# Letting the shared-expert units run across the boundaries of the routed-expert phase: pending down products, buffer zones and PSUM rings

A Trainium2 kernel in raw Bass, reviewed for correctness before it was run.

## The reference

~~~python
import numpy as np
import jax
import jax.numpy as jnp
def _softmax(x, axis=-1):
    return jax.nn.softmax(x, axis=axis)
def _gelu(x):
    return jax.nn.gelu(x, approximate=True)
def _silu(x):
    return jax.nn.silu(x)
def _sigmoid(x):
    return jax.nn.sigmoid(x)
def _layernorm(x, axis=-1, eps=1e-05):
    m = jnp.mean(x, axis=axis, keepdims=True)
    v = jnp.var(x, axis=axis, keepdims=True)
    return (x - m) / jnp.sqrt(v + eps)
def _scatter_add(tgt, idx, src, axis=0):
    return tgt.at[idx].add(src)
def _segment_sum(src, seg, n):
    return jax.ops.segment_sum(src, seg, n)
kernel_name = 'mk_macaron_d1_jaxref_r8_869317'
def setup_inputs(seed: int=0):
    np.random.seed(seed)
    _w = jnp.asarray
    def _L0_attn_setup():
        import math
        import jax, jax.numpy as jnp
        import numpy as np
        B, L, HID = (2, 256, 256)
        H = 16
        D = HID // H
        EPS = 1e-06
        ROPE_BASE = 10000.0
        BETA_MIN, BETA_MAX = (0.8, 0.9995)
        def _rope_cache(seq_len, dim):
            half = dim // 2
            inv_freq = 1.0 / ROPE_BASE ** (jnp.arange(half, dtype=jnp.float32) / float(half))
            t = jnp.arange(seq_len, dtype=jnp.float32)
            freqs = t[:, None] * inv_freq[None, :]
            return (jnp.cos(freqs), jnp.sin(freqs))
        def _apply_rope(x, cos, sin):
            half = x.shape[-1] // 2
            xe, xo = (x[..., :half], x[..., half:])
            c = cos[None, None]
            s = sin[None, None]
            return jnp.concatenate([xe * c - xo * s, xe * s + xo * c], axis=-1)
        def _deltanet(x, Wq, Wk, Wv, Wg, bg, Wo, bo):
            Bb, Ll, _ = x.shape
            split = lambda t: t.reshape(Bb, Ll, H, D).transpose(0, 2, 1, 3)
            q = split(x @ Wq)
            k = split(x @ Wk)
            v = split(x @ Wv)
            cos, sin = _rope_cache(Ll, D)
            q = _apply_rope(q, cos, sin)
            k = _apply_rope(k, cos, sin)
            beta = jax.nn.sigmoid(x @ Wg + bg)
            beta = jnp.clip(beta, BETA_MIN, BETA_MAX).transpose(0, 2, 1)
            phi_q = jax.nn.elu(q) + 1.0
            phi_k = jax.nn.elu(k) + 1.0
            pq = phi_q.transpose(2, 0, 1, 3)
            pk = phi_k.transpose(2, 0, 1, 3)
            vt = v.transpose(2, 0, 1, 3)
            bt = beta.transpose(2, 0, 1)
            S0 = jnp.zeros((Bb, H, D, D), jnp.float32)
            z0 = jnp.zeros((Bb, H, D), jnp.float32)
            def step(carry, inp):
                S, z = carry
                pq_t, pk_t, v_t, b_t = inp
                S = S * b_t[..., None, None] + pk_t[..., :, None] * v_t[..., None, :]
                z = z * b_t[..., None] + pk_t
                numer = jnp.einsum('bhd,bhde->bhe', pq_t, S)
                denom = jnp.sum(pq_t * z, axis=-1, keepdims=True) + EPS
                return ((S, z), numer / denom)
            (_, _), y = jax.lax.scan(step, (S0, z0), (pq, pk, vt, bt))
            y = y.transpose(1, 0, 2, 3).reshape(Bb, Ll, HID)
            return y @ Wo + bo
        key = jax.random.key(seed)
        ks = jax.random.split(key, 6)
        sc = 1.0 / math.sqrt(HID)
        return {'x': jax.random.normal(ks[0], (B, L, HID), jnp.float32), 'Wq': jax.random.normal(ks[1], (HID, HID), jnp.float32) * sc, 'Wk': jax.random.normal(ks[2], (HID, HID), jnp.float32) * sc, 'Wv': jax.random.normal(ks[3], (HID, HID), jnp.float32) * sc, 'Wg': jax.random.normal(ks[4], (HID, H), jnp.float32) * sc, 'bg': jnp.full((H,), math.log(0.98 / (1.0 - 0.98)), jnp.float32), 'Wo': jax.random.normal(ks[5], (HID, HID), jnp.float32) * sc, 'bo': jnp.zeros((HID,), jnp.float32)}
    _L0_attn_in = _L0_attn_setup()
    def _L0_ffn_setup():
        import jax, jax.numpy as jnp
        import numpy as np
        B, L, D = (2, 128, 256)
        E, K = (8, 2)
        H, HS = (176, 352)
        key = jax.random.key(seed)
        ks = jax.random.split(key, 9)
        s = 0.02
        return {'x': jax.random.normal(ks[0], (B, L, D), dtype=jnp.float32), 'gate_w': jax.random.normal(ks[1], (E, D), dtype=jnp.float32) * s, 'w_gate': jax.random.normal(ks[2], (E, D, H), dtype=jnp.float32) * s, 'w_up': jax.random.normal(ks[3], (E, D, H), dtype=jnp.float32) * s, 'w_down': jax.random.normal(ks[4], (E, H, D), dtype=jnp.float32) * s, 'shgate_w': jax.random.normal(ks[5], (D,), dtype=jnp.float32) * s, 'shw_gate': jax.random.normal(ks[6], (D, HS), dtype=jnp.float32) * s, 'shw_up': jax.random.normal(ks[7], (D, HS), dtype=jnp.float32) * s, 'shw_down': jax.random.normal(ks[8], (HS, D), dtype=jnp.float32) * s}
    _L0_ffn_in = _L0_ffn_setup()
    _d = {'L0_attn_x': _L0_attn_in['x'], 'L0_attn_Wq': _L0_attn_in['Wq'], 'L0_attn_Wk': _L0_attn_in['Wk'], 'L0_attn_Wv': _L0_attn_in['Wv'], 'L0_attn_Wg': _L0_attn_in['Wg'], 'L0_attn_bg': _L0_attn_in['bg'], 'L0_attn_Wo': _L0_attn_in['Wo'], 'L0_attn_bo': _L0_attn_in['bo'], 'L0_ffn_gate_w': _L0_ffn_in['gate_w'], 'L0_ffn_w_gate': _L0_ffn_in['w_gate'], 'L0_ffn_w_up': _L0_ffn_in['w_up'], 'L0_ffn_w_down': _L0_ffn_in['w_down'], 'L0_ffn_shgate_w': _L0_ffn_in['shgate_w'], 'L0_ffn_shw_gate': _L0_ffn_in['shw_gate'], 'L0_ffn_shw_up': _L0_ffn_in['shw_up'], 'L0_ffn_shw_down': _L0_ffn_in['shw_down']}
    _x0 = _d['L0_attn_x']
    _d['L0_attn_x'] = jax.random.normal(jax.random.fold_in(jax.random.key(seed), 1), (4, 1024, 256), dtype=_x0.dtype)
    del _x0
    return _d
def reference(L0_attn_x, L0_attn_Wq, L0_attn_Wk, L0_attn_Wv, L0_attn_Wg, L0_attn_bg, L0_attn_Wo, L0_attn_bo, L0_ffn_gate_w, L0_ffn_w_gate, L0_ffn_w_up, L0_ffn_w_down, L0_ffn_shgate_w, L0_ffn_shw_gate, L0_ffn_shw_up, L0_ffn_shw_down):
    def _L0_attn_ref(x, Wq, Wk, Wv, Wg, bg, Wo, bo):
        import math
        import jax, jax.numpy as jnp
        import numpy as np
        B, L, HID = (2, 256, 256)
        H = 16
        D = HID // H
        EPS = 1e-06
        ROPE_BASE = 10000.0
        BETA_MIN, BETA_MAX = (0.8, 0.9995)
        def _rope_cache(seq_len, dim):
            half = dim // 2
            inv_freq = 1.0 / ROPE_BASE ** (jnp.arange(half, dtype=jnp.float32) / float(half))
            t = jnp.arange(seq_len, dtype=jnp.float32)
            freqs = t[:, None] * inv_freq[None, :]
            return (jnp.cos(freqs), jnp.sin(freqs))
        def _apply_rope(x, cos, sin):
            half = x.shape[-1] // 2
            xe, xo = (x[..., :half], x[..., half:])
            c = cos[None, None]
            s = sin[None, None]
            return jnp.concatenate([xe * c - xo * s, xe * s + xo * c], axis=-1)
        def _deltanet(x, Wq, Wk, Wv, Wg, bg, Wo, bo):
            Bb, Ll, _ = x.shape
            split = lambda t: t.reshape(Bb, Ll, H, D).transpose(0, 2, 1, 3)
            q = split(x @ Wq)
            k = split(x @ Wk)
            v = split(x @ Wv)
            cos, sin = _rope_cache(Ll, D)
            q = _apply_rope(q, cos, sin)
            k = _apply_rope(k, cos, sin)
            beta = jax.nn.sigmoid(x @ Wg + bg)
            beta = jnp.clip(beta, BETA_MIN, BETA_MAX).transpose(0, 2, 1)
            phi_q = jax.nn.elu(q) + 1.0
            phi_k = jax.nn.elu(k) + 1.0
            pq = phi_q.transpose(2, 0, 1, 3)
            pk = phi_k.transpose(2, 0, 1, 3)
            vt = v.transpose(2, 0, 1, 3)
            bt = beta.transpose(2, 0, 1)
            S0 = jnp.zeros((Bb, H, D, D), jnp.float32)
            z0 = jnp.zeros((Bb, H, D), jnp.float32)
            def step(carry, inp):
                S, z = carry
                pq_t, pk_t, v_t, b_t = inp
                S = S * b_t[..., None, None] + pk_t[..., :, None] * v_t[..., None, :]
                z = z * b_t[..., None] + pk_t
                numer = jnp.einsum('bhd,bhde->bhe', pq_t, S)
                denom = jnp.sum(pq_t * z, axis=-1, keepdims=True) + EPS
                return ((S, z), numer / denom)
            (_, _), y = jax.lax.scan(step, (S0, z0), (pq, pk, vt, bt))
            y = y.transpose(1, 0, 2, 3).reshape(Bb, Ll, HID)
            return y @ Wo + bo
        return _deltanet(x, Wq, Wk, Wv, Wg, bg, Wo, bo)
    def _L0_ffn_ref(x, gate_w, w_gate, w_up, w_down, shgate_w, shw_gate, shw_up, shw_down):
        import jax, jax.numpy as jnp
        import numpy as np
        B, L, D = (2, 128, 256)
        E, K = (8, 2)
        H, HS = (176, 352)
        b, l, d = x.shape
        xf = x.reshape(-1, d)
        logits = jnp.einsum('td,ed->te', xf.astype(jnp.float32), gate_w)
        probs = jax.nn.softmax(logits.astype(jnp.float32), axis=-1)
        weights, indices = jax.lax.top_k(probs, K)
        weights = (weights / weights.sum(-1, keepdims=True)).astype(x.dtype)
        onehot = jax.nn.one_hot(indices, E, dtype=x.dtype)
        combine = jnp.einsum('tk,tke->te', weights, onehot)
        g = jnp.einsum('td,edh->teh', xf, w_gate)
        u = jnp.einsum('td,edh->teh', xf, w_up)
        h = jax.nn.silu(g) * u
        out = jnp.einsum('teh,ehd,te->td', h.astype(jnp.float32), w_down.astype(jnp.float32), combine.astype(jnp.float32))
        sgate = jax.nn.sigmoid(xf @ shgate_w)[:, None]
        sh = jax.nn.silu(xf @ shw_gate) * (xf @ shw_up) @ shw_down
        out = out + (sgate * sh).astype(jnp.float32)
        return out.astype(x.dtype).reshape(b, l, d)
    x = L0_attn_x
    x = x + 0.5 * _L0_ffn_ref(_layernorm(x, axis=-1), L0_ffn_gate_w, L0_ffn_w_gate, L0_ffn_w_up, L0_ffn_w_down, L0_ffn_shgate_w, L0_ffn_shw_gate, L0_ffn_shw_up, L0_ffn_shw_down)
    x = x + _L0_attn_ref(_layernorm(x, axis=-1), L0_attn_Wq, L0_attn_Wk, L0_attn_Wv, L0_attn_Wg, L0_attn_bg, L0_attn_Wo, L0_attn_bo)
    x = x + 0.5 * _L0_ffn_ref(_layernorm(x, axis=-1), L0_ffn_gate_w, L0_ffn_w_gate, L0_ffn_w_up, L0_ffn_w_down, L0_ffn_shgate_w, L0_ffn_shw_gate, L0_ffn_shw_up, L0_ffn_shw_down)
    return x
_drawn_inputs = setup_inputs
def setup_inputs(seed=0):
    import zlib
    import numpy as np
    out = dict(_drawn_inputs(seed))
    spreads = {'L0_attn_bg': (3.891820192337036, 0.2), 'L0_attn_bo': (0.0, 0.1)}
    factors = {'L0_attn_Wq': 3.128,
     'L0_attn_Wg': 2.952,
     'L0_ffn_gate_w': 6.897,
     'L0_ffn_w_gate': 6.031,
     'L0_ffn_w_up': 5.977,
     'L0_ffn_w_down': 5.959,
     'L0_ffn_shgate_w': 8.0,
     'L0_ffn_shw_gate': 5.836,
     'L0_ffn_shw_up': 5.763,
     'L0_ffn_shw_down': 5.757}
    for name, (base, spread) in spreads.items():
        noise = np.random.default_rng([zlib.crc32(name.encode()), seed]).standard_normal(out[name].shape)
        drawn = base * np.exp(spread * noise) if base else spread * noise
        out[name] = jnp.asarray(drawn.astype(out[name].dtype))
    for name, factor in factors.items():
        out[name] = (out[name] * factor).astype(out[name].dtype)
    return out
~~~

## The kernel before

This version passed the check below.

Parts that the change does not touch are left out, as marked.

~~~python
import concourse.bass as bass
from concourse import mybir
from collections import namedtuple
from contextlib import ExitStack
import numpy as np
F32 = mybir.dt.float32
F32R = mybir.dt.float32r
U32 = mybir.dt.uint32
I32 = mybir.dt.int32
ALU = mybir.AluOpType
ACT = mybir.ActivationFunctionType
AX = mybir.AxisListType
B, L, D = 4, 1024, 256
HEADS, DH = 16, 16
E, HE, HS = 8, 176, 352
P = 128
KD = D // P
GT = 4
GN = GT * P
NT = B * L // P
NG = NT // GT
CB = L // P
NR = E + 2
VW = DH + 2
VP = 32
NATURAL = [8 * a + 2 * b + o for a in range(2) for o in range(2) for b in range(4)]
QKV = 3 * D
LN_EPS, DEN_EPS = 1e-5, 1e-6
BETA_MIN, BETA_MAX = 0.8, 0.9995
SLOTS = 2 * NT + E - 1
ROWS = B * L
ES = ROWS + P
RW = D + 4
PADS = 2 * E - 1
HALF = GN // 2
HJ = (P, P, HS - 2 * P)
REST = HE - P
DUP = 64
ROUND = 12582912.0
C_ID = 0
C_IOTA = C_ID + P
C_HALF = C_IOTA + P
C_FIRST = C_HALF + GT
C_CAUSAL = C_FIRST
C_ONES = C_CAUSAL + P
C_ROPE = C_ONES + P
C_PAR = C_ROPE + CB * 16
C_TOK = C_PAR + 2
C_OWN = C_TOK + NT + PADS
C_EXP = C_OWN + GT
C_ROW = C_EXP + 2 * P
C_SEG = C_ROW + E
C_PAIR = C_SEG + E * GT
C_ALL = C_PAIR + 16
# ... lines 55 to 85 left out
Use = namedtuple("Use", "bank n full")
Norm = namedtuple("Norm", "kind g f slot before xn used")
RINGS = {"feed": dict(T=(0, 1, 2), GU=(3, 4, 5), PY=(6, 7)),
         "experts": dict(T=(0, 1, 2, 3, 4), G=(5, 6, 7)),
         "attend": dict(T=(5, 6, 7), O=(4,), R=(4,), W=(0,), D=(1,))}
WHEN = dict(scores=0.0, mask=0.15, select=0.3, turn_copy=-0.55, back=1.25, attend=1.35, proj=-1.65, rope=-1.55, v_copy=-1.2,
            rope_sum=-1.3, turn=-0.6, values=0.5, ocopy=0.7, wo_turn=1.72, wo_copy=1.75, state=0.76, phi_exp=-1.1, state_sum=0.85, state_scale=0.9, state_wide=1.5,
            wo=1.95, phi=-0.8, wo_add=1.98, tile_stats=-8.1, tile_stats2=2.85, sum=-12.5, bias=-1.1,
            stats=-5.1, power=-5.05, scale=-4.7, xt=-4.15, xt_copy=-4.1, xt_low=-4.05, beta=-2.7, beta_tanh=-2.6, beta_decay=-2.5, decay=-1.9, decay_read=-1.85)
WHEN2 = dict(stats=5.9, power=5.95, scale=6.3, xt=6.75, xt_copy=6.8, xt_low=6.85, gap=0.05, rout=7.6, rout_copy=7.65, rturn=7.75, top=7.8, top_tanh=7.9, rank=8.75, place=8.95, scatter=9.9, every=1.0)
FEED = dict(split=-1.2, split_every=0.17, stats=-3.0, power=-2.95, scale=-2.6, half=0.1, xt=-2.0, xt_copy=-1.95, xt_low=-1.9, gap=0.15, rout=-1.5, rout_copy=-1.48, rturn=-1.45, top=-1.4, top_tanh=-1.3,
            rank=-1.0, place=-0.9, scatter=-0.8, every=0.2, unit=0.0, unit_every=0.155, table=0.2, ends=0.3, slots=0.6, blank=-1.6, fixed=1.0, low_dve=5.0)
RAMP = (6, 7)
UNITS = dict(fill=-9.5, fill_every=0.6, after=33.5, after_every=0.35)
AFTER_UNITS = 14
LAG = 3
SLOT_OF = ((0, 1, 2, 0, 4, 3, 1, 2), (0, 2, 1, 3, 4, 2, 0, 5))
ROUTE_SLOT = 5
MB = 2
AWAY = 3
A_SLOT = (0, 2)
EARLY, LATE = (0, 1, 7, 2), (3, 4, 5, 6)
def getr(table, key):
    return table.setdefault(key, [])
class Plan:
    def __init__(self):
        self.steps, self.at, self.norms = [], {}, []
        self.uses, self.fulls = [0] * 8, [0] * 8
        self.turn = {}
        self.phase = "feed"
        self.slot_last = {}
        self.scored = 0
        self.units, self.units_by, self.low, self.low_on = 0, {}, [], "pool"
        self.pending, self.unit_key, self.rs, self.xn_turn, self.xn_last = [], [], {}, {}, {}
        self.stage()
    def take(self, key, kind="T"):
        ring = RINGS[self.phase][kind]
        k = self.turn.get((self.phase, kind), 0)
        self.turn[self.phase, kind] = k + 1
        b = ring[k % len(ring)]
        self.at[key] = Use(b, self.uses[b], self.fulls[b])
        self.uses[b] += 1
        self.fulls[b] += kind not in ("PY", "O")
        if kind in ("W", "D"):
            self.at["masked", key] = self.scored
    def add(self, name, *a):
        self.steps.append((name, a))
    def norm(self, kind, g, f, slot, last):
        ring = (0,) if kind == "A" else ((0, 1, 2), (1, 3))[f]
        turn = self.xn_turn.get((kind, f), 0)
        xn = ring[turn % len(ring)]
        self.xn_turn[kind, f] = turn + 1
        self.norms.append([kind, g, f, slot, self.slot_last.get(slot), xn, self.xn_last.get(xn)])
        self.xn_last[xn] = len(self.norms) - 1
        self.slot_last[slot] = last
# ... lines 141 to 154 left out
    def before(self, f, g):
        r = getr(self.rs, (f, g))
        slot = SLOT_OF[f][g] if f == 0 else ROUTE_SLOT
        return [lambda: (r.append(self.norm("F", g, f, slot, ("gu", f, g, 1, 2) if f == 0 else ("rout", len(self.norms)))), self.add("stats", r[0]), self.add("power", r[0])),
                lambda: self.add("scale", r[0], 0), lambda: self.add("scale", r[0], 1)]
    def route(self, f, g):
        r = getr(self.rs, (f, g))
        return ([lambda: self.xt(r[0], 0), lambda: self.xt(r[0], 1), lambda: self.rout(r[0]), lambda: self.add("weights", r[0]),
                 lambda: (self.take(("rank", r[0])), self.add("rank", r[0])), lambda: self.add("place", r[0])]
                + [lambda c=c: self.add("scatter", r[0], c) for c in range(GT)])
    def shared(self, f, g):
        return [lambda hf=hf, j=j: self.unit(f, g, hf, j) for hf in range(2) for j in range(3)]
    def unit(self, f, g, hf, j):
        m = self.units
        self.units += 1
        self.take(("gu", f, g, hf, j), "GU")
        self.add("gate_up", f, g, SLOT_OF[f][g], hf, j, m)
        self.unit_key.append(("gu", f, g, hf, j))
        self.low.append(self.low_on)
        if self.pending:
            self.add("hidden", self.pending[-1][4], self.pending[-1][3])
        if len(self.pending) == LAG:
            self.down()
        self.pending.append((f, g, hf, j, m))
    def down(self):
        f, g, hf, j, m = self.pending.pop(0)
        if j == 0:
            self.take(("py", f, g, hf), "PY")
        self.add("down", f, g, hf, j, m)
        if j == 2:
            self.add("shared_add", f, g, hf, m)
    def flush(self):
        if self.pending:
            self.add("hidden", self.pending[-1][4], self.pending[-1][3])
        while self.pending:
            self.down()
    def experts(self, f):
        self.phase = "experts"
        self.units_by[f] = self.units
        for j in range(4):
            self.add("fetch", f, j)
        self.xg(f, 0)
        self.xg(f, 1)
        for j in range(SLOTS + 3):
            if j < SLOTS:
                self.take(("g", f, j), "G")
                self.add("expert_up", f, j)
            if 0 <= j - 1 < SLOTS:
                self.take(("ht", f, j - 1))
                self.add("expert_turn", f, j - 1)
            if 0 <= j - 2 < SLOTS:
                self.take(("y", f, j - 2))
                self.add("expert_down", f, j - 2)
            if j + 2 < SLOTS:
                self.xg(f, j + 2)
            if j + 4 < SLOTS:
                self.add("fetch", f, j + 4)
    def xg(self, f, j):
        self.take(("xg", f, j))
        self.add("expert_x", f, j)
    def stage(self):
        self.first()
        self.experts(0)
        self.phase = "feed"
        self.attention([s for g in RAMP for s in self.shared(0, g)])
        self.experts(1)
        self.phase = "feed"
        rest = [s for g in LATE for s in self.shared(1, g)]
        self.sums(1, LATE + EARLY)
        for g in EARLY:
            self.add("store", g)
        self.low_on = "dve"
        for s in rest:
            s()
        self.flush()
        for g in LATE:
            self.add("store", g)
    def sums(self, f, groups):
        for k, g in enumerate(groups):
            self.add("sum", f, g, 0)
            if k:
                self.add("sum", f, groups[k - 1], 1)
        self.add("sum", f, groups[-1], 1)
    def first(self):
        items, w = [], FEED
# ... lines 240 to 243 left out
        for k in range(NP):
            on(w["split"] + k * w["split_every"], lambda k=k: (self.add("split", k), self.add("load", k + 2) if k + 2 < NP else None))
        on(w["split"] + NP * w["split_every"], lambda: self.add("lows_store"))
        for g in range(NG):
            r = getr(self.rs, (0, g))
            on(g + w["stats"], lambda g=g, r=r: (r.append(self.norm("F", g, 0, SLOT_OF[0][g], ("gu", 0, g, 1, 2))), self.add("stats", r[0])))
            on(g + w["power"], lambda r=r: self.add("power", r[0]))
            for h in range(2):
# ... lines 252 to 263 left out
            for c in range(GT):
                on(g + w["scatter"] + c * w["every"], lambda r=r, c=c: self.add("scatter", r[0], c))
        units = [s for g in range(NG) if g not in RAMP for s in self.shared(0, g)]
        for k, unit in enumerate(units):
            on(w["unit"] + k * w["unit_every"], unit)
        last = NG - 1 + w["table"]
        on(w["blank"], lambda: self.add("blank"))
        for f in range(2):
            on(w["fixed"] + f, lambda f=f: self.add("fixed", f))
        on(last, lambda: (self.take(("count", 0)), self.add("count", 0)))
        on(last + w["ends"], lambda: self.add("ends", 0))
        on(last + w["slots"], lambda: self.add("slots", 0))
        for at, _, step in sorted(items, key=lambda x: x[:2]):
            self.low_on = "dve" if at > w["low_dve"] else "pool"
            step()
        self.low_on = "dve"
        self.flush()
    def attention(self, fill):
        items = []
        def put(name, at, *args, before=None):
            def step():
                if before is not None:
                    before()
                self.add(name, *[a[0] if isinstance(a, list) else a for a in args])
            items.append((at + WHEN[name], len(items), step))
        def take(key, kind="T"):
            return lambda: self.take((key[0], *[a[0] if isinstance(a, list) else a for a in key[1:]]), kind)
        def on(at, step):
            items.append((at, len(items), step))
# ... lines 293 to 298 left out
        for n in range(NT):
# ... lines 300 to 302 left out
            for name in ("rope", "v_copy", "rope_sum", "phi_exp", "phi", "turn_copy", "mask", "select", "ocopy", "attend", "wo_copy", "wo_add"):
                put(name, n, n)
            put("turn", n, n, before=take(("turn", n)))
            put("scores", n, n, before=lambda n=n: self.score(n))
            put("values", n, n, before=take(("o", n), "O"))
# ... lines 308 to 351 left out
        for n, g in ((NT - 2, 0), (NT, 1), (NT + 1, 2), (NT + 1, 3)):
            on(n, lambda g=g: self.add("xt_load", g))
        self.low_on = "dve"
        for k, unit in enumerate(fill):
            on(UNITS["fill"] + k * UNITS["fill_every"], unit)
        on(UNITS["fill"] + len(fill) * UNITS["fill_every"], self.flush)
        on(UNITS["fill"] + len(fill) * UNITS["fill_every"], lambda: self.enter("attend"))
        units = [s for g in EARLY for s in self.shared(1, g)]
        on(UNITS["after"], lambda: self.enter("feed"))
        for k, unit in enumerate(units[:AFTER_UNITS]):
            on(UNITS["after"] + k * UNITS["after_every"], unit)
        for _, _, step in sorted(items, key=lambda x: x[:2]):
            step()
        units = units[AFTER_UNITS:]
        self.take(("count", 1))
        self.add("count", 1)
        for s in units[:1]:
            s()
        self.add("ends", 1)
        self.add("slots", 1)
        for s in units[1:]:
            s()
        self.flush()
        for g in (6, 5, 4):
            self.add("xt_load", g)
        self.add("lows_load")
    def score(self, n):
        self.at["scores", n] = tuple(self.uses[:4])
        self.scored = n + 1
    def enter(self, phase):
        self.phase = phase
def mix(first, second, between):
    n, m = len(first), len(second)
    done = 0
    for k, s in enumerate(first):
        s()
        while done * n < (k + 1) * m and done < m:
            second[done]()
            done += 1
        between()
NP = 2 + E // 2 + E // 2 + KD
def run(plan, parts):
    for name, a in plan.steps:
        if name in parts:
            parts[name](*a)
def build(nc, x_d, wq_d, wk_d, wv_d, wg_d, bg_d, wo_d, bo_d, gw_d, eg_d, eu_d, ed_d, sgw_d, sg_d, su_d, sd_d, c_d, rows_d, y_d, xt_d, lows_d, out_d):
    plan = Plan()
    at, units, norms = plan.at, plan.unit_key, [Norm(*n) for n in plan.norms]
    ctx = ExitStack()
    with ctx:
        def sb(name, shape, dt=F32):
            return ctx.enter_context(nc.sbuf_tensor(name, shape, dt))
        def sem(name):
            return ctx.enter_context(nc.semaphore(name))
        X = sb("X", [P, NT, D])
        CN = sb("CN", [P, C_ALL])
        SGU = [sb(f"SGU{k}", [P, 2, KD, HS], F32R) for k in "hl"]
        SD = [sb(f"SD{k}", [P, 3, D], F32R) for k in "hl"]
        EGU = [sb(f"EGU{k}", [P, E, KD, 2 * HE], F32R) for k in "hl"]
        ED = [sb(f"ED{k}", [P, E, D], F32R) for k in "hl"]
        ER = sb("ER", [P, E, D], F32R)
        WP = [sb(f"WP{k}", [P, KD, QKV], F32R) for k in "hl"]
        WO = sb("WO", [P, KD, D])
        R32 = sb("R32", [P, KD, VP])
        G32 = sb("G32", [P, KD, VP])
        LT = sb("LT", [P, P])
        HBG = sb("HBG", [P, 1])
        ST, STA = sb("ST", [P, GT, 6]), sb("STA", [P, GT, 6])
        MV = sb("MV", [P, GT, 2])
        VE = sb("VE", [P, GT])
        NM = sb("NM", [P, GT])
        RS = sb("RS", [P, GT])
        NB = sb("NB", [P, GT])
        LG = sb("LG", [P, GT, E + 1])
        TOP = sb("TOP", [P, GT, 8])
        IDX = sb("IDX", [P, GT, 8], U32)
        CS = sb("CS", [P, E * GT])[:, :]
        GAP = sb("GAP", [P, GT])
        GTH = sb("GTH", [P, GT])
        SGT = sb("SGT", [P, GT])
        WY = sb("WY", [P, 8])
        SGC = sb("SGC", [P, NT])
        POSU = sb("POSU", [P, 2, NT], U32)
        POS = sb("POS", [P, 2, GT])
        EJ = sb("EJ", [P, SLOTS + 1])
        YIDX = sb("YIDX", [P, 8], U32)
        EID = sb("EID", [1, SLOTS + 1], I32)
        SRC = sb("SRC", [1, SLOTS + 1], I32)
        NEI = sb("NEI", [1, E], I32)
        SLOTW, ZN = 2 * KD * GN, 10 * KD * GN
        ZH = ZN + 3 * GT * RW
        ZT = ZH + 2 * GT * D
        SIZE = ZT + 1536 + 480
        with nc.sbuf_tensor("MEMR", [P, SIZE], F32R) as MEMR:
            pass
        MEM = sb("MEM", [P, SIZE])
        def zone(a, b):
            top = [a]
            def part(n, dt=F32):
                x = top[0]
                top[0] += n
                assert top[0] <= b, (top, b)
                return MEM[:, x:x + n] if dt == F32 else MEMR[:, x:x + n]
            return part
        part = zone(0, ZN)
        LOWS = EGU[1][:, E - AWAY:E, :, :].rearrange("p e k n -> p (e k n)")
        SLOT = [MEMR[:, k * SLOTW:(k + 1) * SLOTW] for k in range(5)] + [LOWS[:, 0:SLOTW]]
        XT = [[m[:, k * KD * GN:(k + 1) * KD * GN].rearrange("p (k n) -> p k n", k=KD) for k in range(2)] for m in SLOT]
        part = zone(ZN, ZH)
        XN = [part(GT * RW).rearrange("p (c d) -> p c d", c=GT) for _ in range(3)]
        part = zone(ZH, ZT)
        HH = [part(HALF, F32R) for _ in range(3)]
        HL = [part(HALF, F32R) for _ in range(3)]
        TH = [part(HALF) for _ in range(2)]
        part = zone(3 * SLOTW, ZN)
        STG = [part(1408) for _ in range(2)]
        part = zone(ZT, ZT + 1536)
        CMPE = part((SLOTS + 1) * E).rearrange("p (j e) -> p j e", e=E)
        TILES, CUM, LEAP = (part(E) for _ in range(3))
        SRCF = part(SLOTS + 1)[0:1, :]
        FILL = sb("FILL", [P, RW + PADS - 1])[:, :]
        part = zone(ZT + 1536, SIZE)
        HOT = part(2 * GT * E).rearrange("p (k t e) -> p k t e", k=2, e=E)
        TMP = part(2 * GT * E).rearrange("p (k t e) -> p k t e", k=2, e=E)
        MXE, PB = part(GT * E), part(GT * E).rearrange("p (t e) -> p t e", e=E)
        MX = MXE.rearrange("p (e t) -> p t e", t=GT)
        RUN = part((NT + 1) * E).rearrange("p (t e) -> p t e", e=E)
        part = zone(ZN, SIZE)
        XG = [part(RW) for _ in range(4)]
        YS = [part(D) for _ in range(3)]
        TE = [part(HE) for _ in range(2)]
        H = [part(2 * P) for _ in range(2)]
        XGR, HTR = ([[part(D, F32R).rearrange("p (k t) -> p k t", k=2) for _ in range(2)] for _ in range(2)] for _ in range(2))
        part = zone(3 * SLOTW, ZN)
        RC, RT = part(2 * D), part(2 * D)
        QK = [part(2 * D) for _ in range(2)]
        VF = [part(HEADS * VW + VP - VW) for _ in range(3)]
        VA = [f[:, 0:HEADS * VW].rearrange("p (h d) -> p h d", d=VW) for f in VF]
        XN.append(part(GT * RW).rearrange("p (c d) -> p c d", c=GT))
        part = zone(ZT, ZT + 1536)
        QT = [part(2 * P).rearrange("p (a t) -> p a t", a=2) for _ in range(2)]
        OT = part(4 * P)
        BT, DP = part(P), part(P)
        EN = part(GT)
        IDEC = [part(GT * HEADS).rearrange("p (c h) -> p c h", c=GT) for _ in range(2)]
        PT = [part(2 * GT).rearrange("p (a c) -> p a c", a=2) for _ in range(3)]
        DN, RD = part(HEADS), part(HEADS)
        part = zone(ZH - GT * RW, ZH)
        KM = [part(4 * P).rearrange("p (a o t) -> p a o t", a=2, o=2) for _ in range(2)]
        part = zone(SLOTW, 2 * SLOTW)
        AMS = part(16 * P).rearrange("p (b i t) -> p b i t", b=4, i=4)
        part = zone(ZH, ZT)
        U = [part(4 * VW).rearrange("p (a n) -> p a n", a=2) for _ in range(B)]
        UW = [part(HEADS * VW).rearrange("p (i b d) -> p i b d", i=4, b=4) for _ in range(B)]
        Y = part(D).rearrange("p (h d) -> p h d", d=DH)
        YT = part(D).rearrange("p (k t) -> p k t", k=KD)
        PSA = ctx.enter_context(nc.psum_tensor("PSA", [P, 8 * 512], F32))
        PS = [PSA[:, k * 512:(k + 1) * 512] for k in range(8)]
        SCORES = PSA[:, 0:4 * 512].rearrange("p (b i t) -> p b i t", b=4, i=4)
# ... lines 511 to 616 left out
        DVE_PIECES = (0, 1)
# ... lines 618 to 629 left out
        def low_done(eng, m):
            eng.wait_ge(s_hl if plan.low[m] == "pool" else s_hv, lows(plan.low[m], m) + 1)
        def y_stores(f, k):
            per = len(range(k, SLOTS, 3))
            return 16 * per * (f + 1)
        @block.sync
        def _(sp):
            sp.dma_start(X[:, 0:GT, :], x_view[:, 0]).then_inc(s_x[0], 16)
            sp.dma_start(CN[:, 0:C_FIRST], c_d[:, 0:C_FIRST]).then_inc(s_const, 16)
            def load(k):
# ... lines 640 to 642 left out
                for item in pieces[k][0]:
                    if len(item) == 4:
                        e, kd, w, m = item
                        dst = stage[:, 0:8 * HE].rearrange("p (e k w n) -> p e k w n", e=2, k=KD, w=2)[:, :, kd, w, :]
                        src = m[e:e + 2, kd * P:(kd + 1) * P, :].rearrange("e p h -> p e h")
                    else:
                        rows, a, b, t, src = item
                        dst = stage[0:rows, a:b]
# ... lines 651 to 667 left out
                    sp.dma_start(rows_d[f][E * ES + w * P:E * ES + (w + 1) * P, :], FILL[:, E + w:E + w + RW]).then_inc(s_fill, 16)
            def ends(f):
                sp.wait_ge(s_ends, f + 1)
                ends = [sp.value_load(NEI[0:1, e:e + 1], min_val=e * ES, max_val=e * ES + ROWS) for e in range(E)]
                for e, end in enumerate(ends):
                    sp.dma_start(rows_d[f][bass.ds(end, P), :], FILL[:, e:e + RW]).then_inc(s_fill, 16)
            def fetch(f, j):
                if j == 0:
                    sp.wait_ge(s_slots, f + 1)
                    sp.wait_ge(s_fill, 16 * (2 * (E - 1) + E * (f + 1)))
                    for k in range(3 + f):
                        sp.wait_ge(s_xst[k], stored(f_end(f), k))
                    sp.wait_ge(s_dn, plan.units_by[f])
                    for k in range(KD):
                        taken(sp, ("xt", f_end(f) - 1, k))
                if j >= 4:
                    taken(sp, ("xg", f, j - 4))
                    sp.wait_ge(s_yidx, f * SLOTS + j - 3)
                row = sp.value_load(SRC[0:1, j:j + 1], min_val=0, max_val=E * ES + (E - 2) * P)
                sp.dma_start(XG[j % 4], rows_d[f][bass.ds(row, P), :]).then_inc(s_fetch[j % 4], 16)
            def xt_store(r, g):
                if g == NG - 1:
                    return
                for k in range(KD):
                    taken(sp, ("xt", r, k))
                sp.dma_start(xt_d[g], SLOT[ROUTE_SLOT].bitcast(F32)).then_inc(s_xts[g], 16)
            def xt_load(g):
                slot = SLOT_OF[1][g]
                sp.wait_ge(s_xts[g], 16)
                if g == 0:
                    ready(sp, ("v", NT - GT - 1))
                elif g == 1:
                    ready(sp, ("v", NT - 1))
                elif g == 2:
                    sp.wait_ge(s_av, NT)
                elif g == 3:
                    ready(sp, ("turn", NT - 1))
                elif g == 4:
                    sp.wait_ge(s_av, NT)
                    sp.wait_ge(s_xst[3], stored(f_end(1), 3))
                else:
                    ready(sp, ("gu", 1, {5: 1, 6: 0}[g], 1, 2))
                sp.dma_start(SLOT[slot].bitcast(F32), xt_d[g]).then_inc(s_xtl[g], 16)
            def lows_store():
                for k in (E // 2, 1 + E // 2):
                    sp.wait_ge(s_wlo[k % 2], low_by(k))
                sp.dma_start(lows_d, LOWS.bitcast(F32)).then_inc(s_lows, 16)
            def lows_load():
                ready(sp, ("gu", 1, NG - 1, 1, 2))
                sp.wait_ge(s_lows, 16)
                sp.dma_start(LOWS.bitcast(F32), lows_d).then_inc(s_lows, 16)
            def store(g):
                sp.wait_ge(s_sum[g], 64)
                if g in LATE:
                    sp.wait_ge(s_out, LATE.index(g) + 1)
                sp.dma_start(o_view[:, g], X[:, g * GT:(g + 1) * GT, :]).then_inc(s_store, 16)
            run(plan, {"load": load, "fixed": fixed, "ends": ends, "fetch": fetch, "store": store, "xt_store": xt_store, "xt_load": xt_load, "lows_store": lows_store, "lows_load": lows_load})
            sp.wait_ge(s_store, 16 * NG)
        @block.gpsimd
        def _(pool):
# ... lines 728 to 752 left out
            def sum(f, g, k):
                if k == 0:
                    for y in range(3):
                        pool.wait_ge(s_ys[y], y_stores(f, y))
                    if f == 0 or g in EARLY:
                        for hf in range(2):
                            taken(pool, ("py", f, g, hf))
                else:
                    pool.wait_ge(s_sum[g], 32 * f + 16)
                pool.dma_start(X[:, g * GT:(g + 1) * GT, :], y_view[f][:, g * GT:(g + 1) * GT, k, :], accum_op=ALU.add).then_inc(s_sum[g], 16)
# ... lines 763 to 772 left out
            def blank():
                nc.gpsimd.memset(FILL, 0.0).then_inc(s_zero, 1)
                pool.wait_ge(s_tables, 16)
                pool.wait_ge(s_zero, 1)
                nc.gpsimd.tensor_copy(FILL[:, D + 1:D + 1 + PADS], tok[:, NT:NT + PADS]).then_inc(s_blank, 1)
            def hidden(m, j):
                h = HJ[j]
                if plan.low[m] != "pool":
                    return
                pool.wait_ge(s_hh, m + 1)
                if m >= 3:
                    pool.wait_ge(s_dn, m - 2)
                nc.gpsimd.tensor_tensor(HL[m % 3][0:h, :], TH[m % 2][0:h, :], HH[m % 3][0:h, :].bitcast(F32), ALU.subtract).then_inc(s_hl, 1)
            def expert_x(f, j):
                if j == 0:
                    pool.wait_ge(s_dn, plan.units_by[f])
                    for k in range(3 + f):
                        pool.wait_ge(s_xst[k], stored(f_end(f), k))
                    for k in range(2):
                        h = nc.gpsimd.memset(H[k][:, :], 0.0)
                    h.then_inc(s_pads, 1)
                    pool.wait_ge(s_slots, f + 1)
                pool.wait_ge(s_fetch[j % 4], 16 * (f * len(range(j % 4, SLOTS, 4)) + j // 4 + 1))
                x = XG[j % 4]
                nc.gpsimd.tensor_scalar(YIDX[:, j % 8:j % 8 + 1], x[:, D:D + 1], EJ[:, j:j + 1], x[:, D + 1:D + 2], ALU.is_equal, ALU.add).then_inc(s_yidx, 1)
            def expert_down(f, j):
                taken(pool, ("y", f, j))
                pool.wait_ge(s_yidx, f * SLOTS + j + 1)
                pool.indirect_dma_start(out=y_d[f], out_offset=bass.IndirectOffsetOnAxis(ap=YIDX[:, j % 8:j % 8 + 1], axis=0),
                                        in_=YS[j % 3], in_offset=None).then_inc(s_ys[j % 3], 16)
# ... lines 803 to 811 left out
            def phi(n):
                pool.wait_ge(s_ex, n + 1)
                if n >= 2:
                    ready(pool, ("ds" if n - 2 < NT - B else "turn", n - 2))
                nc.gpsimd.tensor_tensor(QK[n % 2], RC, RT, ALU.add).then_inc(s_qk, 1)
            def state_scale(n):
# ... lines 818 to 828 left out
            def select(n):
                pool.wait_ge(s_mcopy, n + 1)
                nc.gpsimd.affine_select(AMS[:, MB:4], AMS[:, MB:4], [[0, 4 - MB], [0, 4], [1, P]], ALU.is_ge, 0.0, base=0, channel_multiplier=-1).then_inc(s_select, 1)
            run(plan, {"split": split, "power": power, "bias": bias, "sum": sum, "scatter": scatter, "blank": blank, "hidden": hidden, "expert_x": expert_x, "expert_down": expert_down, "attend_start": attend_start,
                       "rope_sum": rope_sum, "phi": phi, "state_scale": state_scale, "state_wide": state_wide, "select": select})
        @block.scalar
        def _(act):
# ... lines 836 to 888 left out
            def gate_up(f, g, slot, hf, j, m):
# ... lines 890 to 895 left out
                a(TH[m % 2][0:h, :], t[0:h, 0:HALF], ACT.Silu).then_inc(s_th, 1)
            def hidden(m, j):
                h = HJ[j]
                taken(act, units[m])
                if m >= 3:
                    act.wait_ge(s_dn, m - 2)
                a(HH[m % 3][0:h, :], TH[m % 2][0:h, :], ACT.Copy).then_inc(s_hh, 1)
            def expert_x(f, j):
# ... lines 904 to 907 left out
            def expert_up(f, j):
                t = ready(act, ("g", f, j))
                if j >= 2:
                    taken(act, ("g", f, j - 2))
                a(TE[j % 2], t[:, 0:HE], ACT.Silu).then_inc(s_te, 1)
            def expert_turn(f, j):
                t = ready(act, ("ht", f, j))
# ... lines 915 to 938 left out
            def turn_copy(n):
# ... lines 940 to 943 left out
                for odd in range(2):
                    last = a(KM[n % 2][:, :, odd, :], t[:, 1], ACT.Copy, scale=CN[:, C_PAR + odd:C_PAR + odd + 1])
                last.then_inc(free(("turn", n)), 1)
            def mask(n):
                act.wait_ge(s_sc, 4 * n + 4)
# ... lines 949 to 965 left out
        def _(dve):
# ... lines 967 to 1035 left out
            def gate_up(f, g, slot, hf, j, m):
                h = HJ[j]
                t = PS[at["gu", f, g, hf, j].bank]
                dve.wait_ge(s_th, m + 1)
                v.tensor_tensor(TH[m % 2][0:h, :], t[0:h, HALF:2 * HALF], TH[m % 2][0:h, :], ALU.mult).then_inc(free(("gu", f, g, hf, j)), 1)
            def hidden(m, j):
                if plan.low[m] != "dve":
                    return
                h = HJ[j]
                dve.wait_ge(s_hh, m + 1)
                if m >= 3:
                    dve.wait_ge(s_dn, m - 2)
                v.tensor_tensor(HL[m % 3][0:h, :], TH[m % 2][0:h, :], HH[m % 3][0:h, :].bitcast(F32), ALU.subtract).then_inc(s_hv, 1)
            def shared_add(f, g, hf, m):
                i = g * GT + 2 * hf
                dve.wait_ge(s_dn, m + 1)
                dve.wait_ge(s_wt, f * NG + g + 1)
                if f == 1 and g in LATE:
# ... lines 1054 to 1074 left out
            def slots(f):
# ... lines 1076 to 1090 left out
                settle()
                v.scalar_tensor_tensor(SRC[:, :], iota[0:1, 0:SLOTS + 1], float(P), SRCF, ALU.mult, ALU.add).then_inc(s_slots, 1)
            def expert_x(f, j):
                x, w = XG[j % 4], WY[:, j % 8:j % 8 + 1]
                dve.wait_ge(s_fetch[j % 4], 16 * (f * len(range(j % 4, SLOTS, 4)) + j // 4 + 1))
                v.tensor_scalar(w, x[:, D:D + 1], EJ[:, j:j + 1], x[:, D + 2:D + 3], ALU.is_equal, ALU.mult)
                settle()
                v.tensor_scalar(w, w, x[:, D + 3:D + 4], None, ALU.add)
                dve.wait_ge(s_xgh, f * SLOTS + j + 1)
                t = PS[at["xg", f, j].bank]
                v.tensor_tensor(XGR[j % 2][1][:, :, :], t[:, 0:D].rearrange("p (k t) -> p k t", k=KD), XGR[j % 2][0][:, :, :].bitcast(F32),
                                ALU.subtract).then_inc(free(("xg", f, j)), 1)
            def expert_up(f, j):
                t = PS[at["g", f, j].bank]
                dve.wait_ge(s_te, f * SLOTS + j + 1)
                if j == 0:
                    dve.wait_ge(s_pads, f + 1)
# ... lines 1108 to 1111 left out
                v.tensor_tensor(h[:, P:2 * P].rearrange("p (a n) -> p a n", a=2)[:, :, 0:REST], bc(t[:, HE + P:2 * HE], 1, 2),
                                bc(TE[j % 2][:, P:HE], 1, 2), ALU.mult).then_inc(free(("g", f, j)), 1)
            def expert_turn(f, j):
                dve.wait_ge(s_hth, f * SLOTS + j + 1)
                t = PS[at["ht", f, j].bank]
                v.tensor_tensor(HTR[j % 2][1][:, :, :], t[:, 0:D].rearrange("p (k t) -> p k t", k=2), HTR[j % 2][0][:, :, :].bitcast(F32),
# ... lines 1118 to 1198 left out
        def _(pe):
            mm = nc.tensor.matmul
            PASSES = ((0, 0), (0, 1), (1, 0))
# ... lines 1202 to 1227 left out
            def gate_up(f, g, slot, hf, j, m):
# ... lines 1229 to 1246 left out
                last.then_inc(full(key), 1)
            def down(f, g, hf, j, m):
                h = HJ[j]
                t = PS[at["py", f, g, hf].bank]
# ... lines 1251 to 1255 left out
                for c in range(2):
                    for i, (a, b) in enumerate(PASSES):
                        last = mm(t[:, c * D:(c + 1) * D], (HH, HL)[a][m % 3][0:h, c * P:(c + 1) * P], SD[b][0:h, j, :],
                                  start=j == 0 and i == 0 and c == 0, stop=j == 2 and i == 2, skip_group_check=True)
                last.then_inc(s_dn, 1)
            def rank(r):
                t = fresh(pe, ("rank", r))
# ... lines 1263 to 1273 left out
            def expert_x(f, j):
                t = fresh(pe, ("xg", f, j))
                pe.wait_ge(s_fetch[j % 4], 16 * (f * len(range(j % 4, SLOTS, 4)) + j // 4 + 1))
                for k in range(KD):
                    last = nc.tensor.transpose(t[:, k * P:(k + 1) * P], XG[j % 4][:, k * P:(k + 1) * P], ident)
# ... lines 1279 to 1333 left out
            def proj(n):
# ... lines 1335 to 1341 left out
                for key, n0, n1 in ((("qk", n), 0, 2 * D), (("v", n), 2 * D, 3 * D)):
# ... lines 1343 to 1348 left out
                    last.then_inc(full(key), 1)
            def turn(n):
                t = fresh(pe, ("turn", n))
                pe.wait_ge(s_qk, n + 1)
                for b in range(4):
                    last = nc.tensor.transpose(t[:, b * P:(b + 1) * P], QK[n % 2][:, b * P:(b + 1) * P], ident)
                last.then_inc(full(("turn", n)), 1)
            def scores(n):
                taken(pe, ("turn", n))
# ... lines 1358 to 1421 left out
_INS = ["L0_attn_x", "L0_attn_Wq", "L0_attn_Wk", "L0_attn_Wv", "L0_attn_Wg", "L0_attn_bg", "L0_attn_Wo", "L0_attn_bo",
# ... lines 1423 to 1434 left out
def kernel(**inputs):
# ... lines 1436 to 1439 left out
    for name in _INS:
        a = np.ascontiguousarray(arranged(name, inputs[name]))
        arrays[f"in_{name}"] = a
        args.append(nc.dram_tensor(f"in_{name}", a.shape, mybir.dt.from_np(a.dtype), kind="ExternalInput").ap())
    c = constants()
    arrays["in_constants"] = c
    args.append(nc.dram_tensor("in_constants", c.shape, F32, kind="ExternalInput").ap())
    args.append([nc.dram_tensor(f"expert_rows{f}", (E * ES + (E - 1) * P, RW), F32).ap() for f in range(2)])
    args.append([nc.dram_tensor(f"expert_out{f}", (2 * ROWS + 2 * P * PADS, D), F32).ap() for f in range(2)])
    args.append([nc.dram_tensor(f"rows_turned{g}", (P, 2 * KD * GN), F32).ap() for g in range(NG - 1)])
    args.append(nc.dram_tensor("lows_away", (P, AWAY * KD * 2 * HE), F32).ap())
    args.append(nc.dram_tensor("out", (B, L, D), F32, kind="ExternalOutput").ap())
# ... lines 1452 to 1455 left out
~~~

## The change

The shared-expert pipeline no longer drains before each routed-expert phase. The last `LAG` pending units finish their down products between the first expert slots, and `OVER` units of the next stage start while the last expert slots drain. To allow this, `XG`, `H` and `TE` move into XT slot 0, which leaves `HH`, `HL` and `TH` untouched by the experts. Late group 6 moves to slot 1, the expert start waits for the last reader of slot 0 instead of for every down product, and the GU and PY rings keep one turn count in all phases.

~~~diff
--- before.py
+++ after.py
@@ -97,11 +97,13 @@
             rank=-1.0, place=-0.9, scatter=-0.8, every=0.2, unit=0.0, unit_every=0.155, table=0.2, ends=0.3, slots=0.6, blank=-1.6, fixed=1.0, low_dve=5.0)
 RAMP = (6, 7)
 UNITS = dict(fill=-9.5, fill_every=0.6, after=33.5, after_every=0.35)
 AFTER_UNITS = 14
+OVER = 2
 LAG = 3
-SLOT_OF = ((0, 1, 2, 0, 4, 3, 1, 2), (0, 2, 1, 3, 4, 2, 0, 5))
+SLOT_OF = ((0, 1, 2, 0, 4, 3, 1, 2), (0, 2, 1, 3, 4, 2, 1, 5))
 ROUTE_SLOT = 5
+SLOT_OF_ZERO = (3, 0)
 MB = 2
 AWAY = 3
 A_SLOT = (0, 2)
 EARLY, LATE = (0, 1, 7, 2), (3, 4, 5, 6)
@@ -114,15 +116,16 @@
         self.turn = {}
         self.phase = "feed"
         self.slot_last = {}
         self.scored = 0
-        self.units, self.units_by, self.low, self.low_on = 0, {}, [], "pool"
+        self.units, self.low, self.low_on = 0, [], "pool"
         self.pending, self.unit_key, self.rs, self.xn_turn, self.xn_last = [], [], {}, {}, {}
         self.stage()
     def take(self, key, kind="T"):
-        ring = RINGS[self.phase][kind]
-        k = self.turn.get((self.phase, kind), 0)
-        self.turn[self.phase, kind] = k + 1
+        ring = RINGS["feed" if kind in ("GU", "PY") else self.phase][kind]
+        phase = "feed" if kind in ("GU", "PY") else self.phase
+        k = self.turn.get((phase, kind), 0)
+        self.turn[phase, kind] = k + 1
         b = ring[k % len(ring)]
         self.at[key] = Use(b, self.uses[b], self.fulls[b])
         self.uses[b] += 1
         self.fulls[b] += kind not in ("PY", "O")
@@ -187,19 +190,22 @@
         if self.pending:
             self.add("hidden", self.pending[-1][4], self.pending[-1][3])
         while self.pending:
             self.down()
-    def experts(self, f):
+    def experts(self, f, over):
         self.phase = "experts"
-        self.units_by[f] = self.units
         for j in range(4):
             self.add("fetch", f, j)
         self.xg(f, 0)
         self.xg(f, 1)
+        if self.pending:
+            self.add("hidden", self.pending[-1][4], self.pending[-1][3])
         for j in range(SLOTS + 3):
             if j < SLOTS:
                 self.take(("g", f, j), "G")
                 self.add("expert_up", f, j)
+            if self.pending and j < SLOTS:
+                self.down()
             if 0 <= j - 1 < SLOTS:
                 self.take(("ht", f, j - 1))
                 self.add("expert_turn", f, j - 1)
             if 0 <= j - 2 < SLOTS:
@@ -208,24 +214,26 @@
             if j + 2 < SLOTS:
                 self.xg(f, j + 2)
             if j + 4 < SLOTS:
                 self.add("fetch", f, j + 4)
+            if j >= SLOTS and over:
+                over.pop(0)()
+        self.phase = "feed"
     def xg(self, f, j):
         self.take(("xg", f, j))
         self.add("expert_x", f, j)
     def stage(self):
         self.first()
-        self.experts(0)
-        self.phase = "feed"
-        self.attention([s for g in RAMP for s in self.shared(0, g)])
-        self.experts(1)
-        self.phase = "feed"
-        rest = [s for g in LATE for s in self.shared(1, g)]
+        ramp = [s for g in RAMP for s in self.shared(0, g)]
+        self.experts(0, ramp[:OVER])
+        self.attention(ramp[OVER:])
+        late = [s for g in LATE for s in self.shared(1, g)]
+        self.low_on = "dve"
+        self.experts(1, late[:OVER])
         self.sums(1, LATE + EARLY)
         for g in EARLY:
             self.add("store", g)
-        self.low_on = "dve"
-        for s in rest:
+        for s in late[OVER:]:
             s()
         self.flush()
         for g in LATE:
             self.add("store", g)
@@ -276,9 +284,8 @@
         for at, _, step in sorted(items, key=lambda x: x[:2]):
             self.low_on = "dve" if at > w["low_dve"] else "pool"
             step()
         self.low_on = "dve"
-        self.flush()
     def attention(self, fill):
         items = []
         def put(name, at, *args, before=None):
             def step():
@@ -370,9 +377,8 @@
         self.add("ends", 1)
         self.add("slots", 1)
         for s in units[1:]:
             s()
-        self.flush()
         for g in (6, 5, 4):
             self.add("xt_load", g)
         self.add("lows_load")
     def score(self, n):
@@ -475,13 +481,14 @@
         TMP = part(2 * GT * E).rearrange("p (k t e) -> p k t e", k=2, e=E)
         MXE, PB = part(GT * E), part(GT * E).rearrange("p (t e) -> p t e", e=E)
         MX = MXE.rearrange("p (e t) -> p t e", t=GT)
         RUN = part((NT + 1) * E).rearrange("p (t e) -> p t e", e=E)
-        part = zone(ZN, SIZE)
+        part = zone(0, SLOTW)
         XG = [part(RW) for _ in range(4)]
+        H = [part(2 * P) for _ in range(2)]
+        TE = [part(HE) for _ in range(2)]
+        part = zone(ZN, ZH)
         YS = [part(D) for _ in range(3)]
-        TE = [part(HE) for _ in range(2)]
-        H = [part(2 * P) for _ in range(2)]
         XGR, HTR = ([[part(D, F32R).rearrange("p (k t) -> p k t", k=2) for _ in range(2)] for _ in range(2)] for _ in range(2))
         part = zone(3 * SLOTW, ZN)
         RC, RT = part(2 * D), part(2 * D)
         QK = [part(2 * D) for _ in range(2)]
@@ -676,9 +683,9 @@
                     sp.wait_ge(s_slots, f + 1)
                     sp.wait_ge(s_fill, 16 * (2 * (E - 1) + E * (f + 1)))
                     for k in range(3 + f):
                         sp.wait_ge(s_xst[k], stored(f_end(f), k))
-                    sp.wait_ge(s_dn, plan.units_by[f])
+                    ready(sp, ("gu", f, SLOT_OF_ZERO[f], 1, 2))
                     for k in range(KD):
                         taken(sp, ("xt", f_end(f) - 1, k))
                 if j >= 4:
                     taken(sp, ("xg", f, j - 4))
@@ -705,9 +712,9 @@
                 elif g == 4:
                     sp.wait_ge(s_av, NT)
                     sp.wait_ge(s_xst[3], stored(f_end(1), 3))
                 else:
-                    ready(sp, ("gu", 1, {5: 1, 6: 0}[g], 1, 2))
+                    ready(sp, ("gu", 1, {5: 1, 6: 2}[g], 1, 2))
                 sp.dma_start(SLOT[slot].bitcast(F32), xt_d[g]).then_inc(s_xtl[g], 16)
             def lows_store():
                 for k in (E // 2, 1 + E // 2):
                     sp.wait_ge(s_wlo[k % 2], low_by(k))
@@ -784,9 +791,9 @@
                     pool.wait_ge(s_dn, m - 2)
                 nc.gpsimd.tensor_tensor(HL[m % 3][0:h, :], TH[m % 2][0:h, :], HH[m % 3][0:h, :].bitcast(F32), ALU.subtract).then_inc(s_hl, 1)
             def expert_x(f, j):
                 if j == 0:
-                    pool.wait_ge(s_dn, plan.units_by[f])
+                    ready(pool, ("gu", f, SLOT_OF_ZERO[f], 1, 2))
                     for k in range(3 + f):
                         pool.wait_ge(s_xst[k], stored(f_end(f), k))
                     for k in range(2):
                         h = nc.gpsimd.memset(H[k][:, :], 0.0)
~~~

## The check

The check is the build for the chip, then a run in the instruction-level simulator with its race detector on. The run must end, and the outputs must be finite and agree with the reference within bounds. The ways it can end:

A. it passes
B. a data race: two accesses to the same memory (SBUF, PSUM or DRAM) that nothing orders, a PSUM bank conflict among them
C. a semaphore race: a wait that different increments can meet, or an increment or clear that is not ordered with a wait and can change what the wait sees
D. deadlock or hang: instructions wait on each other for ever, whether the build finds the cycle, the simulator stops, or the run times out
E. NaN or inf turns up in an output or on the way
F. wrong values: finite, but they differ from the reference by more than the check allows
G. a read of memory that was never written or still holds another tile's data, or an access out of bounds
H. the build refuses the kernel: no space, an operand or instruction that the hardware rules do not allow, or a check of the builder such as low-precision accumulation
I. the chip stops the program with an error

## The review, before the run

**Zones.** Slot 0 has `SLOTW` = 2048 words. `XG` 4·260, `H` 2·256 and `TE` 2·176 make 1904, which fits. `YS` 768 plus `XGR`/`HTR` 2048 make 2816 of the 3120 words between `ZN` and `ZH`, which fits. Nothing of the experts overlaps `HH`, `HL` or `TH` any more, so pending units keep their operands.

**Slot 0 before the experts.** Its last readers are group 3 for f=0 and group 0 for f=1. Fetch and the `H` memset both wait with `ready(..., ("gu", f, SLOT_OF_ZERO[f], 1, 2))`. `TE` is written only after a product of fetched rows, so it follows the same wait. Safe. RAMP groups 6 and 7 sit in slots 1 and 2.

**XN zone.** `XGR`, `HTR` and `YS` come after the fetch, which waits for `s_xst` and for `taken(sp, ("xt", f_end(f) - 1, k))`. Safe.

**After the experts.** The attention XT returns to slot 0. The `sum` DMAs wait for all `s_ys` stores, which follow every read of `XG`, `H` and `TE`. This looks ordered, though the norm's own waits are in omitted lines.

**Group 6 in slot 1.** `xt_load(6)` now waits for `("gu", 1, 2, 1, 2)`, the last reader of slot 1. That gate_up is issued before the experts. Safe.

**PSUM rings, the least trusted place.** PY uses banks (6, 7) and the experts' G ring uses (5, 6, 7). Until now `flush()` closed every PY before G was taken. Now a PY is opened inside the expert loop.

Numbers for f=0:
- `first()` issues 6 groups · 6 = 36 units. With `LAG = 3`, units 33, 34 and 35 stay pending. They are j = 0, 1, 2 of group 5, hf 1.
- Units 0 to 32 took 11 PY banks, so the next is turn 11, and 11 % 2 = 1 gives bank 7.
- Turn 0 of G is bank 5, turn 1 is bank 6, turn 2 is bank 7.

The tensor engine's order from the plan is then:
1. `expert_up(0,0)` on bank 5, then `down` of unit 33, which takes PY on bank 7.
2. `expert_up(0,1)` on bank 6, then `down` of unit 34.
3. `take(("g", 0, 2), "G")` gives bank 7 with `uses[7]` already counting the open PY. `expert_up(0,2)` is issued, and only after it `down` of unit 35.

The body of the PE `expert_up` is omitted. Every visible PE use of a bank starts with `fresh`, which by the `Use` counts waits until all earlier uses of the bank are freed. The earlier use is the PY. It is freed by `shared_add`, which has `dve.wait_ge(s_dn, m + 1)` with m = 35, so it needs 36 down increments. The 36th is behind `expert_up(0,2)` in the same in-order queue. The tensor engine waits for something only it can produce.

The Vector queue closes a second loop. DVE `expert_up(0,2)` waits for `s_te`, which needs that same product, and it stands ahead of `shared_add`.

Bank 6 would not have helped: G turn 1 would meet it before unit 34's down. For f=1 the turns happen to fit. 71 slots make G start at bank 7, then 5, 6, 7. PY turn 23 is bank 7, taken after `expert_up(1,0)`, and its third down precedes slot 3. So the fault shows only in the first expert phase.

If `expert_up` lacked that wait, the product would overwrite an open accumulation in bank 7 and the failure would be a race. The design of `take` and `uses` makes that unlikely.

**Other counts.** `hidden` for unit 35 is added once before the loop. `s_dn` is no longer awaited by fetch, so fetch adds no cycle. A leftover use of `units_by` in omitted lines would fail the build, but none is visible.

Numerics are unchanged.

A 4%, B 5%, C 1%, D 86%, E 0.5%, F 1%, G 0.5%, H 1.5%, I 0.5%

Forecast: D

## The result

The version deadlocked.

~~~text
DeadlockException: Deadlock detected!
simulate(): machine quiescent with 5 timeline(s) still parked — deadlock:
  core 0 I-13599: parked on SemWait { wait: SyncWait { sync_type: semaphore, id: 115, ant_name: Some("bank7_free"), wait_mode: sem_ge_imm, wait_value: Some(6), wait_reg: None }, receive_overhead_ns: 12 }
  core 0 I-3100: parked on SemWait { wait: SyncWait { sync_type: semaphore, id: 109, ant_name: Some("bank1_free"), wait_mode: sem_ge_imm, wait_value: Some(16), wait_reg: None }, receive_overhead_ns: 8 }
  core 0 I-376: parked on SemWait { wait: SyncWait { sync_type: semaphore, id: 110, ant_name: Some("bank2_free"), wait_mode: sem_ge_imm, wait_value: Some(15), wait_reg: None }, receive_overhead_ns: 0 }
  core 0 I-5362: parked on SemWait { wait: SyncWait { sync_type: semaphore, id: 107, ant_name: Some("bank7_full"), wait_mode: sem_ge_imm, wait_value: Some(1), wait_reg: None }, receive_overhead_ns: 4 }
  core 0 I-8934: parked on SemWait { wait: SyncWait { sync_type: semaphore, id: 184, ant_name: Some("expert_tanh"), wait_mode: sem_ge_imm, wait_value: Some(3), wait_reg: None }, receive_overhead_ns: 11 }
  Core 0: ACT waits for PE, PE waits for ACT.
  Core 0: ACT is stuck at I-5362 (EventSemaphore, just before kernel.py:919): bank7_full (Sem107) is 0 and must be >= 1. PE I-13621 (Matmult, kernel.py:1302) would add 1, but comes 10 instructions after I-13599, where PE is stuck; 110 more instructions would add to it.
  Core 0: PE is stuck at I-13599 (EventSemaphore, just before kernel.py:1302): bank7_free (Sem115) is 5 and must be >= 6. ACT I-6306 (Activation, kernel.py:952) would add 1, but comes 629 instructions after I-5362, where ACT is stuck; 121 more instructions would add to it.
  Core 0: PL is stuck at I-3100 (EventSemaphore, just before kernel.py:808): bank1_free (Sem109) is 15 and must be >= 16. ACT I-5367 (Activation, kernel.py:930) would add 1, but comes 3 instructions after I-5362, where ACT is stuck; 113 more instructions would add to it.
  Core 0: SP is stuck at I-376 (EventSemaphore, just before kernel.py:693): bank2_free (Sem110) is 14 and must be >= 15. ACT I-5389 (Activation, kernel.py:930) would add 1, but comes 17 instructions after I-5362, where ACT is stuck; 86 more instructions would add to it.
  Core 0: DVE is stuck at I-8934 (EventSemaphore, just before kernel.py:1118): expert_tanh (Sem184) is 2 and must be >= 3. ACT I-5363 (Activation, kernel.py:919) would add 1, but comes 1 instruction after I-5362, where ACT is stuck; 139 more instructions would add to it.
~~~

## The repair

A later version passed the same check. Against the failing version:

~~~diff
--- before.py
+++ after.py
@@ -93,18 +93,19 @@
             wo=1.95, phi=-0.8, wo_add=1.98, tile_stats=-8.1, tile_stats2=2.85, sum=-12.5, bias=-1.1,
             stats=-5.1, power=-5.05, scale=-4.7, xt=-4.15, xt_copy=-4.1, xt_low=-4.05, beta=-2.7, beta_tanh=-2.6, beta_decay=-2.5, decay=-1.9, decay_read=-1.85)
 WHEN2 = dict(stats=5.9, power=5.95, scale=6.3, xt=6.75, xt_copy=6.8, xt_low=6.85, gap=0.05, rout=7.6, rout_copy=7.65, rturn=7.75, top=7.8, top_tanh=7.9, rank=8.75, place=8.95, scatter=9.9, every=1.0)
 FEED = dict(split=-1.2, split_every=0.17, stats=-3.0, power=-2.95, scale=-2.6, half=0.1, xt=-2.0, xt_copy=-1.95, xt_low=-1.9, gap=0.15, rout=-1.5, rout_copy=-1.48, rturn=-1.45, top=-1.4, top_tanh=-1.3,
             rank=-1.0, place=-0.9, scatter=-0.8, every=0.2, unit=0.0, unit_every=0.155, table=0.2, ends=0.3, slots=0.6, blank=-1.6, fixed=1.0, low_dve=5.0)
 RAMP = (6, 7)
 UNITS = dict(fill=-9.5, fill_every=0.6, after=33.5, after_every=0.35)
 AFTER_UNITS = 14
 OVER = 2
+HOLD = 1
 LAG = 3
 SLOT_OF = ((0, 1, 2, 0, 4, 3, 1, 2), (0, 2, 1, 3, 4, 2, 1, 5))
 ROUTE_SLOT = 5
 SLOT_OF_ZERO = (3, 0)
 MB = 2
 AWAY = 3
 A_SLOT = (0, 2)
 EARLY, LATE = (0, 1, 7, 2), (3, 4, 5, 6)
 def getr(table, key):
@@ -187,29 +188,32 @@
         if j == 2:
             self.add("shared_add", f, g, hf, m)
     def flush(self):
         if self.pending:
             self.add("hidden", self.pending[-1][4], self.pending[-1][3])
         while self.pending:
             self.down()
     def experts(self, f, over):
         self.phase = "experts"
+        self.turn["experts", "G"] = 0
         for j in range(4):
             self.add("fetch", f, j)
+        if self.pending:
+            self.add("hidden", self.pending[-1][4], self.pending[-1][3])
+        while len(self.pending) > HOLD:
+            self.down()
         self.xg(f, 0)
         self.xg(f, 1)
-        if self.pending:
-            self.add("hidden", self.pending[-1][4], self.pending[-1][3])
         for j in range(SLOTS + 3):
             if j < SLOTS:
                 self.take(("g", f, j), "G")
                 self.add("expert_up", f, j)
-            if self.pending and j < SLOTS:
+            while self.pending and j < SLOTS:
                 self.down()
             if 0 <= j - 1 < SLOTS:
                 self.take(("ht", f, j - 1))
                 self.add("expert_turn", f, j - 1)
             if 0 <= j - 2 < SLOTS:
                 self.take(("y", f, j - 2))
                 self.add("expert_down", f, j - 2)
             if j + 2 < SLOTS:
                 self.xg(f, j + 2)
~~~

## Which parts matter

Each of these was run through the same check:

- only the part of the repair at lines 102 to 102 (from `LAG = 3`) of the failing version: deadlocked, as before
- only the part of the repair at lines 206 to 206 (from `if self.pending and j < SLOTS:`) of the failing version: passed the check

## Why

**The cause.** `self.down()` under `if self.pending and j < SLOTS:` issues one down product per expert slot. A PY bank that opens in the expert loop therefore stays open across two later slots. The G ring `(5, 6, 7)` shares banks 6 and 7 with PY, and G reaches the open bank first.

**The numbers, f = 0.** `first()` issues 36 units. With `LAG = 3`, units 33, 34 and 35 stay pending; they are j = 0, 1, 2 of one PY group. Units 0 to 32 used PY turns 0 to 10, so the next is turn 11, which is bank 7. Bank 7 has then held turns 1, 3, 5, 7, 9 and 11: six uses, five of them freed. The slot 2 take of G also gets bank 7 and sees `uses[7]` at 6. This is the tool's "bank7_free (Sem115) is 5 and must be >= 6".

**Order on the tensor engine.**
1. Slot 0's product on bank 5, then the down of unit 33, which opens PY on bank 7.
2. Slot 1's product on bank 6, then the down of unit 34.
3. Slot 2's product on bank 7, where PE is stuck.
4. Behind it, the down of unit 35.

The holder opened first, the waiter came next, and the instruction that closes the holder is queued behind the waiter. The DVE `shared_add` that ends the PY group has `dve.wait_ge(s_dn, m + 1)` with m = 35, so it needs that last down. The line that frees the bank is left out, but the count of five fits.

**The other engines.** ACT waits in `expert_up` for "bank7_full", 0 against 1. `fulls` does not count PY, so slot 2 of the first phase is the first full use of bank 7. DVE waits for "expert_tanh" at 3, which is slot 2's `s_te`, and `shared_add` stands behind that wait. Pool and SP wait for increments that the tool places behind ACT's stop.

The tool names "ACT I-6306" as what "would add 1" to bank 7's free count. By line count that is `turn_copy`, a much later user of the bank. The increment the plan expects next is the PY release, presumably among the "121 more".

**The repair.** Turning that `if` into `while` passed alone. All three downs now follow slot 0's product, and no G product stands between the first and last write of the PY group. The pending units start at j = 0, so no PY is open before that point.

For f = 1, G starts at turn 71, bank 7, and PY turn 23 is also bank 7. It is taken after slot 0's product, and its wait for the bank is met once slot 0's use is freed, which by the plan needs nothing behind it. The wait cycle is gone from the instruction order, so this is a cure and does not merely silence the check.

`HOLD = 1` alone deadlocked as before, because nothing in that version reads it. The drain down to `HOLD` before the loop, the earlier `hidden` and the reset of `self.turn["experts", "G"]` are not needed to pass.

By the plan, the drain with `HOLD` would also remove the f = 0 cycle, but it needs the reset. Without it, f = 1 would open PY on bank 7 before slot 0 takes G on bank 7, with the last down behind it. The case without the reset was not run.

No run of the failing version reached its f = 1 phase. The count there says it would have fitted.

## On a chip

A chip would hang too: the waits are in the program, and the skill's PSUM page says that matmuls start and complete in program order, so the last down product cannot pass the blocked one. By the skill's page on debugging hangs, an unsatisfiable set of semaphore waits is a usual cause of a hang, and the execute would end in a timeout.

## The review in hindsight

The review named the right letter and the right place. The deciding step was to number the PY turns (11, hence bank 7) and the G turns (2, hence bank 7), and then to set the three downs between the slots in tensor-engine order. That put the waiter ahead of the third down.

Its turn numbers agree with the tool's count: five PY uses of bank 7 freed, the sixth open. It also foresaw the DVE stop at slot 2's `s_te`.

Two links rested on left-out lines, the `fresh` wait in PE's `expert_up` and the release of the bank by `shared_add`. The review marked the first as an inference and gave the outcome if it failed; it stated the second as fact. The run bears out the first and fits the second. There is no real flaw in the result.

## What to carry to other kernels

When work that was drained at a phase boundary is allowed to run across it, list the rings of both phases that share a bank and count each ring's turn at the boundary. For an accumulation spread over several instructions, place its first and last write in the engine's queue and check that no other user of the same bank stands between them. Do this for every trip of the phase: here turns 11 and 2 met on bank 7 in the first phase, while the count for the second phase fits. A deadlock report may name a much later increment as the missing one, so find the next expected release from the use counts.
